# A change to a kernel

A Trainium2 kernel in raw Bass. Each change is traced through the code before it is run; then its result is given, and at the end why.

## The inputs

From the reference program:

~~~python
kernel_name = 'mk_early_fusion_embed_d2_tok_img768_r4_f2d255'
~~~

The reference program's inputs, by name, type and shape:

~~~text
x: float32 [4, 3, 512, 192]
x_txt: int32 [4, 128]
L0_tok_freq_bands: float32 [6]
L0_tok_W: float32 [192, 6912]
L0_txt_emb: float32 [8000, 192]
L0_txt_norm_w: float32 [2, 192]
L0_txt_in_proj_w: float32 [2, 192, 768]
L0_txt_conv_w: float32 [2, 384, 1, 4]
L0_txt_conv_b: float32 [2, 384]
L0_txt_x_proj_w: float32 [2, 384, 44]
L0_txt_dt_proj_w: float32 [2, 12, 384]
L0_txt_dt_proj_b: float32 [2, 384]
L0_txt_A_log: float32 [2, 384, 16]
L0_txt_D: float32 [2, 384]
L0_txt_out_proj_w: float32 [2, 384, 192]
L0_attn_w_qkv: float32 [576, 192]
L0_attn_b_qkv: float32 [576]
L0_attn_w_proj: float32 [192, 192]
L0_attn_b_proj: float32 [192]
L0_attn_projection: float32 [64, 16]
L0_ffn_Wqkv: float32 [192, 576]
L0_ffn_Wproj: float32 [192, 192]
L0_ffn_Wrouter: float32 [192, 8]
L0_ffn_W1: float32 [8, 192, 768]
L0_ffn_W2: float32 [8, 768, 192]
L0_ffn_ln1_g: float32 [192]
L0_ffn_ln1_b: float32 [192]
L0_ffn_ln2_g: float32 [192]
L0_ffn_ln2_b: float32 [192]
L1_attn_w_qkv: float32 [192, 576]
L1_attn_w_proj: float32 [192, 192]
L1_attn_b_proj: float32 [192]
L1_attn_fir_short_w: float32 [12, 16, 3]
L1_attn_fir_long_w: float32 [12, 16, 7]
L1_attn_mix: float32 [12, 12]
L1_attn_w_prune: float32 [192, 60]
L1_attn_b_prune: float32 [60]
L1_attn_w_g1: float32 [192, 192]
L1_attn_b_g1: float32 [192]
L1_attn_w_g2: float32 [192, 12]
L1_attn_b_g2: float32 [12]
L1_attn_w_id: float32 [192, 192]
L1_attn_id_static_logit: float32 [12]
L1_attn_w_idgate: float32 [192, 12]
L1_attn_b_idgate: float32 [12]
L1_ffn_gate_w: float32 [192, 8]
L1_ffn_gate_b: float32 [8]
L1_ffn_w1: float32 [8, 192, 768]
L1_ffn_b1: float32 [8, 768]
L1_ffn_w2: float32 [8, 768, 192]
L1_ffn_b2: float32 [8, 192]
~~~

## The kernel

This version passes the check below. Parts that the changes do not touch are left out, as marked.

~~~python
import math
from contextlib import ExitStack
import concourse.bass as bass
from concourse import mybir
F32 = mybir.dt.float32
I32 = mybir.dt.int32
BF16 = mybir.dt.bfloat16
ALU = mybir.AluOpType
ACT = mybir.ActivationFunctionType
AX = mybir.AxisListType
B = 4
NI = 512
NT = 128
N = NI + NT
P = 128
TB = N // P
TILES = B * TB
C = 192
CH = C // 2
# ... lines 20 to 25 left out
class InOrder:
    def __init__(self, eng, own, per_turn=0):
        self.eng, self.own, self.per_turn, self.base, self.n = eng, own, per_turn, 0, 0
    def turn(self, i, before=0):
        self.base, self.n = i * self.per_turn + before, 0
    def step(self, ins):
        ins.then_inc(self.own, 1)
        self.n += 1
        self.eng.wait_ge(self.own, self.base + self.n)
    def announce(self, ins, sem, value):
        ins.then_inc(sem, 1)
        self.eng.wait_ge(sem, value)
# ... lines 38 to 40 left out
    def sem_step(self):
        self.eng.sem_inc(self.own, 1)
# ... lines 43 to 51 left out
    def turn(self, i, before=0):
        assert before or self.n in (0, self.per_turn), (self.n, self.per_turn)
        self.base, self.n = i * self.per_turn + before, 0
    def restart(self, i, before=0):
# ... lines 56 to 77 left out
class Memory:
# ... lines 79 to 87 left out
    def sbuf(self, name, shape, dt=F32):
        return self.stack.enter_context(self.nc.sbuf_tensor(f"{self.stage}_{name}", shape, dt))
    def psum(self, name, shape, dt=F32):
        return self.stack.enter_context(self.nc.psum_tensor(f"{self.stage}_{name}", shape, dt))
# ... lines 92 to 94 left out
    def sems(self, *names):
        return [self.sem(n) for n in names]
# ... lines 97 to 105 left out
def image_embedding(nc, h, io):
    with Memory(nc, "img") as m:
# ... lines 108 to 117 left out
        (w_in, x_in0, x_in1, x_free, turns_ready, turns_free, rest_ready, folded_ready, rest_free,
         feat_ready, feat_free, out_ready, out_free, dve_own, pool_own) = m.sems(
            "w_in", "x_in0", "x_in1", "x_free", "turns_ready", "turns_free", "rest_ready", "folded_ready",
            "rest_free", "feat_ready", "feat_free", "out_ready", "out_free", "dve_own", "pool_own")
        x_in = [x_in0, x_in1]
        w_parts = m.sems("w_part0", "w_part1", "w_part2")
        KPART = KTILES // len(w_parts)
        with nc.Block() as block:
            @block.sync
            def _(sp):
                sp.dma_start(freq[:, :], io["freq"]).then_inc(w_in, 16)
                sp.dma_start(shift[:, :], io["sincos_shift"]).then_inc(w_in, 16)
                with sp.Fori(0, B // 2) as bb:
                    for half in range(2):
                        for c in range(JC):
                            n = half * JC + c
                            sp.wait_ge(x_free, bb * (2 * JC) + n + 1)
                            sp.dma_start(x[:, n % 2, :], io["x"][bass.ds(bb * (2 * JC) + n, 1)].rearrange("o p n -> p (o n)")).then_inc(x_in[n % 2], 16)
            @block.gpsimd
            def _(pool):
                pool.sem_inc(x_free, 2)
                pool.wait_ge(w_in, 2 * 16)
                with pool.Fori(0, B // 2) as bb:
                    for half in range(2):
                        for c in range(JC):
                            n = half * JC + c
                            pool.wait_ge(x_in[n % 2], bb * (16 * JC) + 16 * (n // 2 + 1))
# ... lines 145 to 150 left out
                            pool.sem_inc(x_free, 1)
            @block.vector
            def _(dve):
                own = InOrder(dve, dve_own, 2 * UNITS)
                dve.sem_inc(turns_free, 2)
# ... lines 156 to 159 left out
                with dve.Fori(0, B // 2) as bb:
                    own.turn(bb)
                    for half in range(2):
                        b = bb * 2 + half
                        for g in range(UNITS):
# ... lines 165 to 168 left out
                            own.announce(nc.vector.scalar_tensor_tensor(rest[:, g % 2, :], nearest[:, :], ROUND, turns[:, g % 2, :],
                                                                      ALU.subtract, ALU.subtract), rest_ready, at)
                            dve.sem_inc(turns_free, 1)
# ... lines 172 to 181 left out
            def _(act):
                act.sem_inc(rest_free, 2)
# ... lines 184 to 186 left out
                with act.Fori(0, B) as b:
                    for c in range(JC):
                        for f in range(BANDS):
# ... lines 190 to 193 left out
                            if c < JC - 1:
                                nc.scalar.activation(feat[:, g % 3, 0, :], rest[:, g % 2, :], ACT.Sin, scale=-TWO_PI)
                                ins = nc.scalar.activation(feat[:, g % 3, 1, :], folded[:, g % 2, :], ACT.Sin, scale=-TWO_PI,
                                                           bias=shift[:, 1:2])
                            else:
                                ins = nc.scalar.activation(feat[:, g % 3, 0, :], rest[:, g % 2, :], ACT.Sin, scale=-TWO_PI,
                                                           bias=shift[:, 0:1])
                            ins.then_inc(feat_ready, 1)
                            act.wait_ge(feat_ready, at)
                            act.sem_inc(rest_free, 1)
            @block.tensor
            def _(pe):
                pe.sem_inc(feat_free, 3)
                pe.sem_inc(out_free, 8)
                def batch(b, half):
# ... lines 209 to 222 left out
                    pe.sem_inc(out_ready, 1)
                with pe.Fori(0, B // 2) as bb:
                    for half in range(2):
                        batch(bb * 2 + half, half)
LAYERS = 2
VOCAB = 8000
DI = 2 * C
FT = DI // P
STATES = 16
RANK = C // STATES
BC = 2 * STATES
COPIED = 3 * BC
XD = COPIED + RANK
# ... lines 236 to 254 stand in the diff
        rms = m.sbuf("rms", [P, B])
        xn = m.sbuf("xn", [P, B, C])
        xnT = m.sbuf("xnT", [CH, 2, TXT])
        padded = m.sbuf("padded", [P, FT, B, TAPS - 1 + NT])
        conv = m.sbuf("conv", [P, FT, TXT])
        u = m.sbuf("u", [P, FT, TXT])
        gate = m.sbuf("gate", [P, FT, TXT])
        xdbl = m.sbuf("xdbl", [XD, TXT])
        stack = m.sbuf("stack", [COPIED, TXT], BF16)
        part1 = m.sbuf("part1", [COPIED, TXT], BF16)
        part2 = m.sbuf("part2", [COPIED, TXT], BF16)
        part_rest = m.sbuf("part_rest", [COPIED, TXT])
        delta = m.sbuf("delta", [P, FT, TXT])
        e = m.sbuf("e", [P, FT, TXT])
        w = m.sbuf("w", [P, FT, TXT])
        ln_w = m.sbuf("ln_w", [P, FT, TXT])
        lost = m.sbuf("lost", [P, FT, TXT])
        raw_delta = m.sbuf("raw_delta", [P, FT, TXT])
# ... lines 273 to 293 stand in the diff
            @block.sync
# ... lines 295 to 321 stand in the diff
                        pool.wait_ge(read_free, at)
                        pool.wait_ge(c_ready, at)
                        nc.gpsimd.tensor_tensor(read[:, n % 2, :, :], state[:, n % 2, :, :], wide(c_row[:, n % 2, :]),
                                                ALU.mult).then_inc(read_ready, 1)
            @block.vector
            def _(dve):
                own = InOrder(dve, dve_own)
                dve.wait_ge(ids_in, 16)
                own.step(nc.vector.tensor_copy(idf[:, :], ids[:, :]))
                own.step(nc.vector.tensor_scalar(neg[:, :], idf[:, :], 0.0, float(VOCAB), ALU.is_lt, ALU.mult))
                own.step(nc.vector.tensor_tensor(idf[:, :], idf[:, :], neg[:, :], ALU.add))
                own.step(nc.vector.tensor_scalar(idf[:, :], idf[:, :], 0.0, float(VOCAB - 1), ALU.max, ALU.min))
                nc.vector.tensor_copy(rows[:, :], idf[:, :]).then_inc(rows_ready, 1)
# ... lines 335 to 341 stand in the diff
                    for b in range(B):
                        x = h[:, b * TB + TB - 1, :]
                        own.step(nc.vector.tensor_tensor_reduce(out=squares[:, :], in0=x, in1=x, scale=1.0, scalar=0.0,
                                                                op0=ALU.mult, op1=ALU.add, accum_out=rms[:, b:b + 1]))
                    own.step(nc.vector.tensor_scalar(rms[:, :], rms[:, :], 1.0 / C, EPS, ALU.mult, ALU.add))
                    nc.vector.reciprocal(rms[:, :], rms[:, :]).then_inc(square_ready, 1)
# ... lines 348 to 354 stand in the diff
                    for k in range(2):
                        nc.vector.tensor_scalar(xnT[:, k, :], bank[0:CH, XNT + k, :], norm_w[:, k:k + 1], None, ALU.mult).then_inc(xnT_ready, 1)
                    dve.wait_ge(xz_taken, l * 2 * FT + FT)
                    for f in range(FT):
                        for k in range(TAPS):
                            src = padded[:, f, :, k:k + NT]
                            dst = conv[:, f, :].rearrange("p (b t) -> p b t", b=B)
                            tap = par[:, f, CONV_W + k:CONV_W + k + 1]
# ... lines 363 to 366 left out
                            else:
                                nc.vector.scalar_tensor_tensor(dst, src, tap, dst, ALU.mult, ALU.add).then_inc(conv_ready, 1)
                    dve.wait_ge(xd_psum, l + 1)
                    nc.vector.tensor_copy(xdbl[:, :], bank[0:XD, XDB, :]).then_inc(xd_ready, 1)
                    dve.wait_ge(xd_ready, l + 1)
                    parts = [stack[:, :], part1[:, :], part2[:, :]]
                    own.step(split_bf16(nc, own, xdbl[0:COPIED, :], parts, part_rest[:, :]))
                    for p in (1, 2):
                        rows_of = slice(p * BC, (p + 1) * BC)
                        nc.vector.tensor_copy(stack[rows_of, :], parts[p][rows_of, :]).then_inc(stack_ready, 1)
                    dve.wait_ge(dt_psum, l + 1)
                    for f in range(FT):
                        nc.vector.tensor_scalar(raw_delta[:, f, :], bank[:, DT + f, :], par[:, f, DT_B:DT_B + 1], None, ALU.add).then_inc(z_ready, 1)
# ... lines 380 to 406 stand in the diff
                                                                decay[:, n % 2, :, :].rearrange("p f n -> p (f n)"),
                                                                drive[:, :, :].rearrange("p f n -> p (f n)"), 0.0, ALU.mult, ALU.add),
                                   scanned, at + 2)
                    dve.wait_ge(read_free, l * STATES + STATES + 2)
                    for f in range(FT):
                        own.step(nc.vector.scalar_tensor_tensor(conv[:, f, :], u[:, f, :], par[:, f, SKIP:SKIP + 1], bank[:, Y + f, :],
                                                                ALU.mult, ALU.add))
                    own.announce(nc.vector.tensor_tensor(conv[:, :, :], conv[:, :, :], gate[:, :, :], ALU.mult), y_ready, l + 1)
                    dve.wait_ge(out_psum, l + 1)
# ... lines 416 to 419 left out
                    own.ended()
            @block.scalar
            def _(act):
                act.sem_inc(x_ready, 1)
                act.sem_inc(scanned, 2)
                own = InOrder(act, act_own, TXT_ACT_STEPS)
# ... lines 426 to 432 stand in the diff
                    for f in range(FT):
                        act.wait_ge(xz_psum, l * 2 * FT + f + 1)
                        nc.scalar.activation(padded[:, f, :, TAPS - 1:], bank[:, XR + f, :].rearrange("p (b t) -> p b t", b=B),
                                             ACT.Copy).then_inc(xz_taken, 1)
                    for f in range(FT):
                        act.wait_ge(xz_psum, l * 2 * FT + FT + f + 1)
                        nc.scalar.activation(gate[:, f, :], bank[:, RES + f, :], ACT.Silu).then_inc(xz_taken, 1)
                    for f in range(FT):
# ... lines 441 to 456 stand in the diff
                    own.ended()
# ... lines 458 to 467 stand in the diff
                            ins = nc.tensor.transpose(bank[0:CH, XNT + k, b * P:(b + 1) * P], xn[:, b, k * CH:(k + 1) * CH], ident[:, :])
                    ins.then_inc(xnT_psum, 1)
                    pe.wait_ge(xnT_ready, l * 2 + 2)
                    for f in range(2 * FT):
                        for k in range(2):
                            ins = nc.tensor.matmul(bank[:, XR + f, :], in_w[:, k, f * P:(f + 1) * P], xnT[:, k, :], start=(k == 0), stop=(k == 1))
                        ins.then_inc(xz_psum, 1)
                    for f in range(FT):
                        pe.wait_ge(u_ready, l * FT + f + 1)
                        ins = nc.tensor.matmul(bank[0:XD, XDB, :], xp_w[:, f, :], u[:, f, :], start=(f == 0), stop=(f == FT - 1))
                    ins.then_inc(xd_psum, 1)
                    pe.wait_ge(xd_ready, l + 1)
                    pe.wait_ge(xz_taken, l * 2 * FT + 2 * FT)
                    for f in range(FT):
                        ins = nc.tensor.matmul(bank[:, DT + f, :], dt_w[COPIED:, f * P:(f + 1) * P], xdbl[COPIED:, :], start=True, stop=True)
                    ins.then_inc(dt_psum, 1)
                    pe.wait_ge(stack_ready, l * 2 + 2)
                    pe.wait_ge(delta_ready, l + 1)
                    def b_and_c(n):
                        nc.tensor.matmul(bank[:, BN[n % 2], :], pick16[:, n, :], stack[:, :], start=True, stop=True)
                        nc.tensor.matmul(bank[:, CN[n % 2], :], pick16[:, STATES + n, :], stack[:, :], start=True, stop=True).then_inc(bc_psum, 1)
                    for n in range(2):
                        b_and_c(n)
                    for n in range(STATES):
                        pe.wait_ge(read_ready, l * STATES + n + 3)
                        if n + 2 < STATES:
                            b_and_c(n + 2)
                        for f in range(FT):
                            ins = nc.tensor.matmul(bank[:, Y + f, :], ident[:, :], read[:, n % 2, f, :], start=(n == 0), stop=(n == STATES - 1))
                        ins.then_inc(read_free, 1)
                    pe.wait_ge(y_ready, l + 1)
                    for b in range(B):
                        for f in range(FT):
# ... lines 501 to 510 stand in the diff
        self.mv = m.sbuf(f"{name}_mv", [P, TB, 2])
        self.rstd = m.sbuf(f"{name}_rstd", [P, TB])
        self.xn = m.sbuf(f"{name}_xn", [P, TB, C])
        self.xT = m.sbuf(f"{name}_xT", [CH + 1, 2, N])
        self.var_ready = m.sem(f"{name}_var")
        self.rstd_ready = m.sem(f"{name}_rstd")
        self.xn_ready = m.sem(f"{name}_xn")
        self.psum_ready = m.sem(f"{name}_psum")
        self.xT_ready = m.sem(f"{name}_xT")
def rows_of(k, bias=True):
    return slice(0, CH + 1 if bias and k == 1 else CH)
NARROW = 96
NORM_STEPS = 2 * TB + 2
def norm_rows(nc, dve, own, z, src, b, dst=None):
    dst = dst or (lambda s: z.xn[:, s, :])
# ... lines 526 to 535 left out
    for s in range(TB):
        nc.vector.tensor_scalar(dst(s), src(s), z.mv[:, s, 0:1], z.rstd[:, s:s + 1], ALU.subtract, ALU.mult).then_inc(z.xn_ready, 1)
# ... lines 538 to 548 left out
def copy_transposed(nc, bank, xT, ready, scale=None, shift=None):
    for k in range(2):
        for src, dst in ((bank[0:CH, k, :], xT[0:CH, k, 0:4 * P]), (bank[0:CH, 2, k * P:(k + 1) * P], xT[0:CH, k, 4 * P:])):
            if scale is None:
                ins = nc.scalar.activation(dst, src, ACT.Copy)
            else:
                ins = nc.scalar.activation(dst, src, ACT.Identity, scale=scale[:, k:k + 1], bias=shift[:, k:k + 1])
# ... lines 556 to 561 left out
def load(sp, pairs, sem):
    for dst, src in pairs:
        idx = tuple(slice(None) for _ in dst.shape)
# ... lines 565 to 567 left out
GH = H // 2
# ... lines 569 to 574 left out
def performer(nc, h, ident, io):
    with Memory(nc, "perf") as m:
# ... lines 577 to 591 left out
        (loaded, set_up, filled, taken, attn_ready, aT_psum, aT_ready, h_ready, dve_own) = m.sems(
            *"loaded set_up filled taken attn_ready aT_psum aT_ready h_ready dve_own".split())
# ... lines 594 to 597 left out
        with nc.Block() as block:
# ... lines 599 to 605 left out
            def _(dve):
                own = InOrder(dve, dve_own, NORM_STEPS + 2 * TB)
                ring = Ring(dve, banks, filled, taken, PERF_ITEMS)
                dve.sem_inc(taken, len(banks))
# ... lines 610 to 612 left out
                with dve.Fori(0, B) as b:
# ... lines 614 to 657 left out
            def _(act):
# ... lines 659 to 661 left out
                with act.Fori(0, B) as b:
# ... lines 663 to 668 left out
            def _(pe):
# ... lines 670 to 672 left out
                pe.wait_ge(z.xn_ready, TB)
                transpose_rows(nc, pe, lambda s, k: z.xn[:, s, k * CH:(k + 1) * CH], ident, bank, z.psum_ready)
                with pe.Fori(0, B) as b:
# ... lines 676 to 721 left out
                    pe.wait_ge(z.xn_ready, b * TB + 2 * TB)
# ... lines 723 to 737 left out
def attention_operands(nc, h, x1, v, qk_rows, ident, io):
    with Memory(nc, "qk") as m:
# ... lines 740 to 748 left out
        (loaded, set_up, filled, taken, stored, dve_own) = m.sems(*"loaded set_up filled taken stored dve_own".split())
        pairs = ((wqk, io["att_wqk"]), (wv, io["att_wv"]), (ln, io["att_ln"]))
        LOADED = 16 * len(pairs)
        with nc.Block() as block:
            @block.sync
            def _(sp):
                load(sp, pairs, loaded)
                with sp.Fori(0, B) as b:
                    sp.wait_ge(taken, b * QK_ITEMS + len(banks) + 8)
                    for half in range(2):
                        dst = qk_rows[bass.ds(b * 2 * PARTS, 2 * PARTS), half * CH:(half + 1) * CH, :]
# ... lines 760 to 765 left out
            def _(dve):
                own = InOrder(dve, dve_own, 2 * NORM_STEPS + 1 + 8 * 3)
                ring = Ring(dve, banks, filled, taken, QK_ITEMS)
                dve.sem_inc(taken, len(banks))
                dve.sem_inc(stored, 32)
                dve.wait_ge(loaded, LOADED)
                dve.wait_ge(set_up, 1)
                def norms(b, n):
                    norm_rows(nc, dve, own, z0, lambda s: h[:, b * TB + s, :], n, lambda s: x1[:, b * TB + s, :])
                    dve.wait_ge(z0.xn_ready, n * TB + TB)
# ... lines 776 to 778 left out
                with dve.Fori(0, B) as b:
# ... lines 780 to 798 left out
            def _(act):
                act.wait_ge(loaded, LOADED)
                with act.Fori(0, B + 1) as n:
# ... lines 802 to 806 left out
            def _(pe):
                ring = Ring(pe, banks, filled, taken, QK_ITEMS)
                pe.wait_ge(loaded, LOADED)
                pe.wait_ge(z.xn_ready, TB)
                transpose_rows(nc, pe, lambda s, k: z.xn[:, s, k * CH:(k + 1) * CH], ident, bank, z.psum_ready)
                with pe.Fori(0, B) as b:
# ... lines 813 to 828 left out
                    pe.wait_ge(z.xn_ready, b * TB + 2 * TB)
# ... lines 830 to 838 left out
def softmax_attention(nc, x1, v, qk_rows, ident, io):
    with Memory(nc, "att") as m:
# ... lines 841 to 854 left out
        (loaded, set_up, filled, taken, exp_filled, exp_taken, out_filled, out_taken, placed_ready, v_ready, lot_used, ones_ready, dve_own) = m.sems(
            *"loaded set_up filled taken exp_filled exp_taken out_filled out_taken placed_ready v_ready lot_used ones_ready dve_own".split())
        lot_in = m.sems(*(f"lot_in{i}" for i in range(LOTS)))
# ... lines 858 to 862 left out
        with nc.Block() as block:
            @block.sync
            def _(sp):
                load(sp, ((wp, io["att_wp"]),), loaded)
                with sp.Fori(0, B) as b:
                    for lot in range(LOTS):
                        heads = slice(lot * LOT, (lot + 1) * LOT)
                        sp.wait_ge(lot_used, b * LOTS + lot + 1)
                        for i, buf in enumerate((q, k)):
                            for at, pair in enumerate(STACK):
                                src = qk_rows[bass.ds((b * 2 + i) * PARTS + pair[i], 1), lot * LOT * D:(lot + 1) * LOT * D, :]
# ... lines 874 to 880 left out
            def _(dve):
                own = InOrder(dve, dve_own, H * 4)
                ring = Ring(dve, banks, filled, taken, MAX_ITEMS)
                outs = Ring(dve, out_banks, out_filled, out_taken, OUT_ITEMS)
                dve.sem_inc(taken, len(banks))
                dve.sem_inc(out_taken, len(out_banks))
# ... lines 887 to 904 left out
                def take_values(b):
                    nc.vector.tensor_scalar(vb[:, :, :], v[:, bass.ds(b * TB, TB), :, :].rearrange("p s h c -> p s (h c)"), 1.0, None,
# ... lines 907 to 923 left out
                with dve.Fori(0, B - 1) as b:
# ... lines 925 to 936 left out
            def _(act):
                ring = Ring(act, exp_banks, exp_filled, exp_taken, EXP_ITEMS)
                act.sem_inc(exp_taken, len(exp_banks))
                def turn(b, i, old, new):
                    for t in range(TB):
                        if t == ROWS_AT and exists(i, 1, old, new):
# ... lines 943 to 945 left out
                            nc.scalar.activation(q[ROWS:ALL_ROWS, head, 0:4 * P], got[:, 0, :], ACT.Copy)
                            ring.take(nc.scalar.activation(q[ROWS:ALL_ROWS, head, 4 * P:], got[:, 1, 0:P], ACT.Copy))
                        if exists(i, MAX_LAG, old, new):
                            head = (i - MAX_LAG) % H
                            slot = ring.get()
                            ring.take(nc.scalar.activation(halves(probs[:, head % 2, t, :]), two(slot), ACT.Exp, scale=float(D) ** -0.5))
                def transposed():
                    for half in range(2):
                        slot = ring.get()
                        nc.scalar.activation(aT[:, half, 0:4 * P], bank[0:CH, slot, :], ACT.Copy)
                        ring.take(nc.scalar.activation(aT[:, half, 4 * P:], bank[0:CH, slot + 1, 0:P], ACT.Copy))
# ... lines 957 to 968 left out
            def _(pe):
# ... lines 970 to 972 left out
                pe.sem_inc(lot_used, LOTS)
# ... lines 974 to 1004 left out
                def turn(b, i, old, new):
# ... lines 1006 to 1022 left out
                    if v_head is not None and v_head % LOT == LOT - 1:
                        pe.wait_ge(out_filled, outs.base + outs.n)
                        pe.sem_inc(lot_used, 1)
# ... lines 1026 to 1067 left out
def route_tokens(nc, name, k, src, share, table, x_rows, weights, weights_in, ident, ln, io):
    slots = slots_for(k)
    with Memory(nc, f"{name}_route") as m:
# ... lines 1071 to 1074 left out
        before = m.sbuf("before", [P, E, E])
# ... lines 1076 to 1099 left out
        (loaded, set_up, blank_in, home_ready, logits_psum, gap_ready, exp_ready, chosen_ready, counted, where_ready,
         kept, copied, pool_own, scattered, dve_own, router_step) = m.sems(*(
# ... lines 1102 to 1109 left out
        with nc.Block() as block:
            @block.sync
            def _(sp):
                load(sp, pairs, loaded)
                sp.dma_start(x_rows, io[f"{name}_blank"]).then_inc(blank_in, 16)
                for dst, src in weights:
                    sp.dma_start(dst, src).then_inc(weights_in, 16)
            @block.gpsimd
            def _(pool):
                fill(nc, pool, set_up, ((ones[:, :], 1.0), (z.xT[CH:CH + 1, :, :], 1.0)))
                pool.sem_inc(kept, 1)
                with pool.Fori(0, B) as b:
                    pool.wait_ge(z.xn_ready, b * TB + TB)
                    pool.sem_inc(pool_own, 1)
                    nc.gpsimd.tensor_copy(xn[:, bass.ds(b * TB, TB), 0:C], z.xn[:, :, :]).then_inc(copied, 1)
                    pool.wait_ge(copied, b + 1)
                    pool.wait_ge(z.psum_ready, b + 1)
                    pool.sem_inc(kept, 1)
                pool.wait_ge(blank_in, 16)
                pool.wait_ge(where_ready, 1)
                for j in range(k):
                    pool.wait_ge(home_ready, j + 1)
                    pool.sem_inc(pool_own, 1)
# ... lines 1133 to 1204 left out
            def _(act):
# ... lines 1206 to 1210 left out
                if k == 2:
                    act.wait_ge(gap_ready, 1)
                    nc.scalar.activation(share[:, 1, :], share[:, 1, :], ACT.Exp).then_inc(exp_ready, 1)
            @block.tensor
            def _(pe):
                pe.wait_ge(loaded, LOADED)
                pe.wait_ge(set_up, 2)
                with pe.Fori(0, B) as b:
                    pe.wait_ge(z.xn_ready, b * TB + TB)
# ... lines 1220 to 1233 left out
def run_slots(nc, name, k, table, x_rows, y_rows, w1, w2, b2, weights_in, ident, ln):
    slots = slots_for(k)
    rows = CH if k == 2 else CH + 1
    with Memory(nc, f"{name}_slots") as m:
# ... lines 1238 to 1246 left out
        (ones_ready, staged, dest_ready, pool_own, wide_ready, xT_psum, xT_ready, up_psum, hT_ready, y_psum, y_ready) = m.sems(
            *"ones_ready staged dest_ready pool_own wide_ready xT_psum xT_ready up_psum hT_ready y_psum y_ready".split())
        x_in = m.sems("x_in0", "x_in1")
        y_stored = m.sems("y_stored0", "y_stored1")
# ... lines 1251 to 1268 left out
        with nc.Block() as block:
            @block.sync
            def _(sp):
                def turn(i, c, p, exists):
                    if exists(0) and exists(2):
                        sp.wait_ge(xT_psum, i + 1)
                        sp.wait_ge(staged, i + 1)
                        sp.dma_start(x[:, c, :], by_slot(x_rows, i + 2)).then_inc(x_in[c], 16)
                for c in range(2):
                    sp.dma_start(x[:, c, :], by_slot(x_rows, c)).then_inc(x_in[c], 16)
                turns(sp, turn)
            @block.gpsimd
            def _(pool):
                nc.gpsimd.memset(xT[CH:CH + 1, :, :, :], 1.0).then_inc(ones_ready, 1)
                def turn(i, c, p, exists):
                    if exists(-1):
                        pool.wait_ge(y_ready, i + 1)
                        pool.wait_ge(dest_ready, i)
                        pool.sem_inc(pool_own, 1)
# ... lines 1288 to 1293 left out
            def _(dve):
                dve.sem_inc(y_ready, 1)
# ... lines 1296 to 1299 left out
                def turn(i, c, p, exists):
# ... lines 1301 to 1313 left out
                    if exists(-1):
# ... lines 1315 to 1321 left out
                        else:
                            bias = b2[:, bass.ds(preceding[c], 1), :].rearrange("p o c -> p (o c)")
                            ins = nc.vector.tensor_tensor(y[:, 1 - c, :], bank[:, OUT, 0:C], bias, ALU.add)
                        ins.then_inc(y_ready, 1)
                dve.wait_ge(*weights_in)
# ... lines 1327 to 1350 left out
            def _(pe):
                def transpose_x(i, c, p):
                    pe.wait_ge(x_in[c], p * 16 + 16)
# ... lines 1354 to 1383 left out
                pe.wait_ge(*weights_in)
# ... lines 1385 to 1387 left out
def combine(nc, name, k, h, x1, share, y_rows):
    with Memory(nc, f"{name}_combine") as m:
        found = m.sbuf("found", [P, B, k, TB, C])
        base_ready, scaled, added = m.sems("base_ready", "scaled", "added")
        found_in = m.sems(*(f"found_in{b}" for b in range(B)))
        with nc.Block() as block:
# ... lines 1394 to 1424 left out
            def _(act):
                if k == 2:
                    for b in range(B):
                        act.wait_ge(found_in[b], 16 * k)
                        for s in range(TB):
                            t = b * TB + s
                            nc.scalar.activation(found[:, b, 0, s, :], found[:, b, 0, s, :], ACT.Copy, scale=share[:, 0, t:t + 1]).then_inc(scaled, 1)
def experts(nc, h, x1, ident, io, top2):
# ... lines 1433 to 1436 left out
    with Memory(nc, name) as m:
# ... lines 1438 to 1443 left out
        weights_in, ln_in = m.sems("weights_in", "ln_in")
# ... lines 1445 to 1456 left out
CK = 16
# ... lines 1458 to 1468 left out
def mix_paths(nc, h, part, delta_weight, kq, k_rows, v_rows, ident, io):
    with Memory(nc, "mix") as m:
# ... lines 1471 to 1500 left out
        (loaded, set_up, mixer_ready, static_ready, filled, taken, act_filled, act_taken, norm2_ready, norm_ready, unit_ready,
         side_ready, dyn_ready, gap_ready, exp_ready, fir_ready, gate_raw, gate_ready, rows_stored, part_ready,
         dve_own) = m.sems(*(
# ... lines 1504 to 1515 left out
        with nc.Block() as block:
            @block.sync
            def _(sp):
                load(sp, pairs, loaded)
                with sp.Fori(0, B) as b:
                    sp.wait_ge(unit_ready, b + 1)
                    sp.wait_ge(taken, b * MIX_ITEMS + len(banks) + 4 + TB)
                    for dram, buf in ((k_rows, unit[:, :, :]), (v_rows, kv[:, :, C:])):
                        sp.dma_start(dram[bass.ds(b * N, N), :].rearrange("(s p) c -> p s c", p=P), buf).then_inc(rows_stored, 16)
                sp.wait_ge(rows_stored, 32 * B + 32)
            @block.gpsimd
            def _(pool):
                pool.sem_inc(rows_stored, 32)
                fill(nc, pool, set_up, ((vT[:, :, 0:PAD], 0.0), (z.xT[CH:CH + 1, :, :], 1.0), (hidden[CH:CH + 1, :, :], 1.0)))
            @block.vector
            def _(dve):
                setup = InOrder(dve, mixer_ready)
                dve.sem_inc(taken, len(banks))
                dve.sem_inc(part_ready, 1)
# ... lines 1535 to 1621 left out
            def _(act):
                ring = Ring(act, act_banks, act_filled, act_taken, 4)
                act.sem_inc(act_taken, len(act_banks))
# ... lines 1625 to 1629 left out
                with act.Fori(0, B) as b:
# ... lines 1631 to 1639 left out
                    nc.scalar.activation(weights[:, :, :, :], weights[:, :, :, :], ACT.Exp).then_inc(exp_ready, 1)
# ... lines 1641 to 1648 left out
            def _(pe):
# ... lines 1650 to 1660 left out
                pe.wait_ge(z.xn_ready, TB)
                transpose_rows(nc, pe, lambda s, k: z.xn[:, s, k * CH:(k + 1) * CH], ident, bank, z.psum_ready)
                with pe.Fori(0, B) as b:
# ... lines 1664 to 1687 left out
                    pe.wait_ge(z.xn_ready, b * TB + 2 * TB)
# ... lines 1689 to 1712 left out
def chunk_products(nc, kq, grams, reads, keys, values, k_rows, v_rows, mask, upto, g_dram, tt_dram):
    GROUPS = STREAMS * NC // EACH
    with Memory(nc, "gram") as m:
# ... lines 1716 to 1720 left out
        (rows_in, even_ready, odd_ready, filled, taken, stored, a_in, zeroed, solved, back, dve_own, pool_own) = m.sems(
            *"rows_in even_ready odd_ready filled taken stored a_in zeroed solved back dve_own pool_own".split())
        with nc.Block() as block:
# ... lines 1724 to 1730 left out
            def solve(compute, own, eng, e0, e1):
# ... lines 1732 to 1735 left out
                for j in range(CK - 1):
                    shape = [GH * GROUPS, j + 1, e1 - e0, CK - 1 - j]
# ... lines 1738 to 1816 left out
def delta_rule(nc, kq, tt, reads, keys, values, o_rows, mask):
    with Memory(nc, "delta") as m:
# ... lines 1819 to 1824 left out
        (blocks_dve, blocks_pool, zeroed, ks_psum, resid_ready, u_psum, u_ready, s_psum, s_ready, o_psum, o_taken,
         o_stored) = m.sems(*("blocks_dve blocks_pool zeroed ks_psum resid_ready u_psum u_ready s_psum s_ready "
# ... lines 1827 to 1837 left out
        with nc.Block() as block:
# ... lines 1839 to 1860 left out
            def _(dve):
# ... lines 1862 to 1865 left out
                def chunk(step, c, more):
# ... lines 1867 to 1869 left out
                    for z in range(2):
                        dve.wait_ge(u_psum, step * 2 + z + 1)
                        nc.vector.tensor_copy(update[:, z, 0:B, :], own_columns(U + z)).then_inc(u_ready, 1)
# ... lines 1873 to 1890 left out
            def _(act):
                act.sem_inc(o_taken, 2)
                with act.Fori(0, NC // 2) as cc:
                    for c in range(2):
                        step = cc * 2 + c
                        for z in range(2):
                            at = step * 2 + z + 1
                            act.wait_ge(o_psum, at)
                            nc.scalar.activation(values[:, part(z), step, :], own_columns(O + z), ACT.Copy).then_inc(o_taken, 1)
            @block.tensor
            def _(pe):
# ... lines 1902 to 1908 left out
                with pe.Fori(0, NC // 2) as cc:
                    for c in range(2):
# ... lines 1911 to 1919 left out
                        for z in range(2):
                            at = step * 2 + z + 1
                            pe.wait_ge(u_ready, at)
# ... lines 1923 to 1930 left out
def project_paths(nc, h, part, delta_weight, o_rows, ident, io):
    with Memory(nc, "proj") as m:
        delta = m.sbuf("delta", [P, TILES, C])
# ... lines 1934 to 1938 left out
        (loaded, set_up, scaled, context_ready, cT_psum, cT_ready, filled, taken) = m.sems(
# ... lines 1940 to 1942 left out
        with nc.Block() as block:
# ... lines 1944 to 1953 left out
            def _(dve):
                ring = Ring(dve, banks, filled, taken, TB)
                dve.sem_inc(taken, len(banks))
# ... lines 1957 to 2071 left out
    def biased(w, bias, columns=0):
# ... lines 2073 to 2081 left out
    a["txt_par"] = tiles(np.concatenate([i["L0_txt_conv_w"][:, :, 0], i["L0_txt_conv_b"][..., None], i["L0_txt_dt_proj_b"][..., None],
                                         i["L0_txt_A_log"], i["L0_txt_D"][..., None]], -1))
    w = i["L0_txt_x_proj_w"]
    a["x_proj"] = tiles(np.concatenate([w[..., RANK:]] * 3 + [w[..., :RANK]], -1))
    a["dt_proj"] = i["L0_txt_dt_proj_w"]
    a["out_proj"] = tiles(i["L0_txt_out_proj_w"])
# ... lines 2088 to 2147 left out
    io = {k: nc.dram_tensor(f"in_{k}", v.shape, mybir.dt.from_np(v.dtype), kind="ExternalInput").ap()
          for k, v in arrays.items()}
# ... lines 2150 to 2153 left out
~~~

## The check

Each version is built for the chip and then run in the instruction-level simulator with its race detector on. The run must end, and the outputs must be finite and agree with the reference within bounds. A version can fail by a data race, a semaphore race, a deadlock, NaN or inf, wrong values, a read of memory that it has not written, or a refusal by the build. The simulator fills memory that was never written with NaN and refuses most reads of bytes that still belong to an earlier tile. The race detector takes semaphore waits and drains, with what follows from them, as order. Queue order serves between TensorE's matmuls and transposes, except in the row-tile case below; on another engine it does not order a compute instruction's write after an earlier compute instruction's read, whatever the distance. It also counts as data races, when nothing orders them, two engines on one PSUM bank and 32-partition quadrant, reads included; two matmuls from different row tiles of one tiling mode into one bank and quadrant; and two Pool instructions in which different Q7 cores both read or both write the same 16 partitions, the cores being counted from each operand's start partition. A wait on an engine's compute instruction covers its earlier compute instructions. Most reads of SBUF or PSUM bytes last written under another tensor's name are refused, padding included.

## Change 1, to the kernel above

~~~diff
--- before.py
+++ after.py
@@ -236,19 +236,18 @@
 TAPS = 4
 CONV_W, CONV_B, DT_B, A_LOG, SKIP, PARAMS = 0, 4, 5, 6, 22, 23
 TXT = B * NT
-NO_PAST = 200.0
 def text_embedding(nc, h, ident, io):
     with Memory(nc, "txt") as m:
         ids = m.sbuf("ids", [P, B], I32)
         idf = m.sbuf("idf", [P, B])
         neg = m.sbuf("neg", [P, B])
         rows = m.sbuf("rows", [P, B], I32)
-        in_w = m.sbuf("in_w", [CH, 2, 2 * DI])
-        norm_w = m.sbuf("norm_w", [CH, 2])
-        par = m.sbuf("par", [P, FT, PARAMS])
-        xp_w = m.sbuf("xp_w", [P, FT, XD])
-        dt_w = m.sbuf("dt_w", [XD, DI])
-        out_w = m.sbuf("out_w", [P, FT, C])
+        layer_in_w = m.sbuf("in_w", [CH, LAYERS, 2, 2 * DI])
+        layer_norm_w = m.sbuf("norm_w", [CH, LAYERS, 2])
+        layer_par = m.sbuf("par", [P, LAYERS, FT, PARAMS])
+        layer_xp_w = m.sbuf("xp_w", [P, LAYERS, FT, XD])
+        layer_dt_w = m.sbuf("dt_w", [XD, LAYERS, DI])
+        layer_out_w = m.sbuf("out_w", [P, LAYERS, FT, C])
         pick = m.sbuf("pick", [COPIED, BC, P])
         pick16 = m.sbuf("pick16", [COPIED, BC, P], BF16)
         squares = m.sbuf("squares", [P, C])
@@ -273,21 +272,22 @@
         du = m.sbuf("du", [P, FT, TXT])
         decay_rate = m.sbuf("decay_rate", [P, FT, STATES])
         decay = m.sbuf("decay", [P, 2, FT, TXT])
-        exponent = m.sbuf("exponent", [P, 2, FT, TXT])
         drive = m.sbuf("drive", [P, FT, TXT])
         state = m.sbuf("state", [P, 2, FT, TXT])
         read = m.sbuf("read", [P, 2, FT, TXT])
         c_row = m.sbuf("c_row", [P, 2, TXT])
         bank = m.psum("bank", [P, 8, 512])
         XNT, XR, RES, XDB, DT, BN, CN, Y, OUT = 0, 2, 5, 0, 5, (0, 1), (5, 6), 2, 0
-        (ids_in, fixed_in, weights_in, weights_free, rows_ready, x_in, padding, xn_ready, xnT_psum, xnT_ready, xz_psum,
-         xz_taken, conv_ready, u_ready, xd_psum, xd_ready, dt_psum, e_ready, rate_ready, delta_ready, exponent_ready,
+        weights_in = m.sems(*(f"weights_in{l}" for l in range(LAYERS)))
+        WEIGHTS = 16 * 6
+        (ids_in, fixed_in, rows_ready, x_in, padding, xn_ready, xnT_psum, xnT_ready, xz_psum,
+         xz_taken, conv_ready, u_ready, xd_psum, xd_ready, dt_psum, e_ready, delta_ready,
          decay_ready, scanned, c_ready, bc_psum, stack_ready, pick_ready, read_ready, read_free, y_ready, out_psum, x_ready,
-         dve_own, act_own, square_ready, root_ready, a_log_ready, z_ready, w_ready, ln_ready) = m.sems(*(
-            "ids_in fixed_in weights_in weights_free rows_ready x_in padding xn_ready xnT_psum xnT_ready xz_psum "
-            "xz_taken conv_ready u_ready xd_psum xd_ready dt_psum e_ready rate_ready delta_ready exponent_ready "
+         dve_own, act_own, square_ready, root_ready, a_log_ready, z_ready, ln_ready) = m.sems(*(
+            "ids_in fixed_in rows_ready x_in padding xn_ready xnT_psum xnT_ready xz_psum "
+            "xz_taken conv_ready u_ready xd_psum xd_ready dt_psum e_ready delta_ready "
             "decay_ready scanned c_ready bc_psum stack_ready pick_ready read_ready read_free y_ready out_psum x_ready "
-            "dve_own act_own square_ready root_ready a_log_ready z_ready w_ready ln_ready").split())
+            "dve_own act_own square_ready root_ready a_log_ready z_ready ln_ready").split())
         def wide(ap):
             return ap.rearrange("p (o n) -> p o n", o=1).to_broadcast([P, FT, TXT])
         with nc.Block() as block:
@@ -295,27 +295,22 @@
             def _(sp):
                 sp.dma_start(ids[:, :], io["ids"]).then_inc(ids_in, 16)
                 sp.dma_start(pick[:, :, :], io["pick"]).then_inc(fixed_in, 16)
-                with sp.Fori(0, LAYERS) as l:
-                    sp.wait_ge(weights_free, l + 1)
-                    for dst, name in ((in_w, "in_proj"), (norm_w, "norm_w"), (par, "txt_par"), (xp_w, "x_proj"),
-                                      (dt_w, "dt_proj"), (out_w, "out_proj")):
-                        src = io[name][bass.ds(l, 1)]
-                        if len(src.shape) == 4:
-                            sp.dma_start(dst[:, :, :], src.rearrange("o p a b -> p (o a) b")).then_inc(weights_in, 16)
-                        else:
-                            dst = dst[COPIED:, :] if name == "dt_proj" else dst[:, :]
-                            sp.dma_start(dst, src.rearrange("o p a -> p (o a)")).then_inc(weights_in, 16)
+                for l in range(LAYERS):
+                    for dst, name in ((layer_in_w[:, l, :, :], "in_proj"), (layer_norm_w[:, l, :], "norm_w"), (layer_par[:, l, :, :], "txt_par"),
+                                      (layer_xp_w[:, l, :, :], "x_proj"), (layer_dt_w[COPIED:, l, :], "dt_proj"),
+                                      (layer_out_w[:, l, :, :], "out_proj")):
+                        sp.dma_start(dst, io[name][l]).then_inc(weights_in[l], 16)
             @block.gpsimd
             def _(pool):
                 nc.gpsimd.memset(padded[:, :, :, :], 0.0).then_inc(padding, 1)
-                nc.gpsimd.memset(exponent[:, :, :, :], NO_PAST).then_inc(padding, 1)
+                nc.gpsimd.memset(decay[:, :, :, :], 0.0).then_inc(padding, 1)
                 pool.sem_inc(read_ready, 2)
                 pool.wait_ge(padding, 2)
                 pool.wait_ge(rows_ready, 1)
                 for b in range(B):
                     nc.gpsimd.indirect_dma_start(out=h[:, b * TB + TB - 1, :], out_offset=None, in_=io["emb"],
                                                  in_offset=bass.IndirectOffsetOnAxis(ap=rows[:, b:b + 1], axis=0)).then_inc(x_in, 16)
-                with pool.Fori(0, LAYERS) as l:
+                for l in range(LAYERS):
                     for n in range(STATES):
                         at = l * STATES + n + 1
                         pool.wait_ge(scanned, at + 2)
@@ -335,7 +330,8 @@
                 before = own.n
                 own = InOrder(dve, dve_own, TXT_DVE_STEPS)
                 dve.wait_ge(x_in, 16 * B)
-                with dve.Fori(0, LAYERS) as l:
+                for l in range(LAYERS):
+                    norm_w, par = layer_norm_w[:, l, :], layer_par[:, l, :, :]
                     own.turn(l)
                     own.base = own.base + before
                     dve.wait_ge(x_ready, l * B + 1)
@@ -348,7 +344,7 @@
                     dve.wait_ge(root_ready, l + 1)
                     for b in range(B):
                         nc.vector.tensor_scalar(xn[:, b, :], h[:, b * TB + TB - 1, :], rms[:, b:b + 1], None, ALU.mult).then_inc(xn_ready, 1)
-                    dve.wait_ge(weights_in, l * 96 + 96)
+                    dve.wait_ge(weights_in[l], WEIGHTS)
                     nc.vector.tensor_scalar(par[:, :, A_LOG:A_LOG + STATES], par[:, :, A_LOG:A_LOG + STATES], 88.7, None,
                                             ALU.min).then_inc(a_log_ready, 1)
                     dve.wait_ge(xnT_psum, l + 1)
@@ -380,27 +376,17 @@
                     dve.wait_ge(z_ready, l * FT + FT)
                     own.step(nc.vector.tensor_scalar(delta[:, :, :], raw_delta[:, :, :], 0.0, None, ALU.max))
                     dve.wait_ge(e_ready, l + 1)
-                    own.announce(nc.vector.tensor_scalar(w[:, :, :], e[:, :, :], 1.0, None, ALU.add), w_ready, l + 1)
+                    own.step(nc.vector.tensor_scalar(w[:, :, :], e[:, :, :], 1.0, None, ALU.add))
                     own.step(nc.vector.scalar_tensor_tensor(lost[:, :, :], w[:, :, :], -1.0, e[:, :, :], ALU.add, ALU.subtract))
                     own.step(nc.vector.tensor_tensor(delta[:, :, :], delta[:, :, :], lost[:, :, :], ALU.subtract))
                     dve.wait_ge(ln_ready, l + 1)
                     own.announce(nc.vector.tensor_tensor(delta[:, :, :], delta[:, :, :], ln_w[:, :, :], ALU.add), delta_ready, l + 1)
                     dve.wait_ge(u_ready, l * FT + FT)
                     own.step(nc.vector.tensor_tensor(du[:, :, :], delta[:, :, :], u[:, :, :], ALU.mult))
-                    def exponents(n):
-                        if n >= 2:
-                            dve.wait_ge(decay_ready, l * STATES + n - 1)
-                        for f in range(FT):
-                            later = [a.rearrange("p (b t) -> p b t", b=B)[:, :, 1:] for a in (exponent[:, n % 2, f, :], delta[:, f, :])]
-                            nc.vector.tensor_scalar(later[0], later[1], decay_rate[:, f, n:n + 1], NO_PAST, ALU.mult, ALU.min).then_inc(exponent_ready, 1)
-                    dve.wait_ge(rate_ready, l + 1)
-                    exponents(0)
                     for n in range(STATES):
                         at = l * STATES + n + 1
                         dve.wait_ge(bc_psum, at)
                         own.step(nc.vector.tensor_tensor(drive[:, :, :], du[:, :, :], wide(bank[:, BN[n % 2], :]), ALU.mult))
-                        if n + 1 < STATES:
-                            exponents(n + 1)
                         dve.wait_ge(decay_ready, at)
                         dve.wait_ge(read_ready, at)
                         own.announce(nc.vector.tensor_tensor_scan(state[:, n % 2, :, :].rearrange("p f n -> p (f n)"),
@@ -426,7 +412,8 @@
                 act.wait_ge(padding, 2)
                 act.wait_ge(fixed_in, 16)
                 nc.scalar.activation(pick16[:, :, :], pick[:, :, :], ACT.Copy).then_inc(pick_ready, 1)
-                with act.Fori(0, LAYERS) as l:
+                for l in range(LAYERS):
+                    par = layer_par[:, l, :, :]
                     own.turn(l)
                     act.wait_ge(square_ready, l + 1)
                     nc.scalar.activation(rms[:, :], rms[:, :], ACT.Sqrt).then_inc(root_ready, 1)
@@ -441,16 +428,19 @@
                         act.wait_ge(conv_ready, l * FT + f + 1)
                         nc.scalar.activation(u[:, f, :], conv[:, f, :], ACT.Silu, bias=par[:, f, CONV_B:CONV_B + 1]).then_inc(u_ready, 1)
                     act.wait_ge(a_log_ready, l + 1)
-                    own.announce(nc.scalar.activation(decay_rate[:, :, :], par[:, :, A_LOG:A_LOG + STATES], ACT.Exp), rate_ready, l + 1)
+                    own.step(nc.scalar.activation(decay_rate[:, :, :], par[:, :, A_LOG:A_LOG + STATES], ACT.Exp))
+                    own.step(nc.scalar.activation(decay_rate[:, :, :], decay_rate[:, :, :], ACT.Copy, scale=-1.0))
                     act.wait_ge(z_ready, l * FT + FT)
                     own.step(nc.scalar.activation(e[:, :, :], raw_delta[:, :, :], ACT.Abs))
                     own.announce(nc.scalar.activation(e[:, :, :], e[:, :, :], ACT.Exp, scale=-1.0), e_ready, l + 1)
-                    act.wait_ge(w_ready, l + 1)
-                    nc.scalar.activation(ln_w[:, :, :], w[:, :, :], ACT.Ln).then_inc(ln_ready, 1)
+                    nc.scalar.activation(ln_w[:, :, :], e[:, :, :], ACT.Ln, bias=1.0).then_inc(ln_ready, 1)
+                    act.wait_ge(delta_ready, l + 1)
                     for n in range(STATES):
                         act.wait_ge(scanned, l * STATES + n + 1)
-                        act.wait_ge(exponent_ready, (l * STATES + n + 1) * FT)
-                        nc.scalar.activation(decay[:, n % 2, :, :], exponent[:, n % 2, :, :], ACT.Exp, scale=-1.0).then_inc(decay_ready, 1)
+                        for f in range(FT):
+                            later = [a.rearrange("p (b t) -> p b t", b=B)[:, :, 1:] for a in (decay[:, n % 2, f, :], delta[:, f, :])]
+                            ins = nc.scalar.activation(later[0], later[1], ACT.Exp, scale=decay_rate[:, f, n:n + 1])
+                        ins.then_inc(decay_ready, 1)
                         act.wait_ge(bc_psum, l * STATES + n + 1)
                         act.wait_ge(read_ready, l * STATES + n + 1)
                         nc.scalar.activation(c_row[:, n % 2, :], bank[:, CN[n % 2], :], ACT.Copy).then_inc(c_ready, 1)
@@ -458,10 +448,10 @@
             @block.tensor
             def _(pe):
                 pe.sem_inc(read_free, 2)
-                pe.sem_inc(weights_free, 1)
                 pe.wait_ge(pick_ready, 1)
-                with pe.Fori(0, LAYERS) as l:
-                    pe.wait_ge(weights_in, l * 96 + 96)
+                for l in range(LAYERS):
+                    in_w, xp_w, dt_w, out_w = layer_in_w[:, l, :, :], layer_xp_w[:, l, :, :], layer_dt_w[:, l, :], layer_out_w[:, l, :, :]
+                    pe.wait_ge(weights_in[l], WEIGHTS)
                     for b in range(B):
                         pe.wait_ge(xn_ready, l * B + b + 1)
                         for k in range(2):
@@ -501,10 +491,8 @@
                             ins = nc.tensor.matmul(bank[:, OUT + b // 2, (b % 2) * C:(b % 2 + 1) * C], conv[:, f, b * P:(b + 1) * P],
                                                    out_w[:, f, :], start=(f == 0), stop=(f == FT - 1))
                     ins.then_inc(out_psum, 1)
-                    pe.wait_ge(out_psum, l + 1)
-                    pe.sem_inc(weights_free, 1)
-TXT_DVE_STEPS = 41
-TXT_ACT_STEPS = 1
+TXT_DVE_STEPS = 42
+TXT_ACT_STEPS = 3
 class Normed:
     def __init__(self, m, name):
         self.stats = m.sbuf(f"{name}_stats", [P, TB, 6])
~~~

### Trace

**1. The diff, hunk by hunk.**
- Constants and allocations: `NO_PAST` goes. Six weight tensors gain a `LAYERS` axis in dim 1.
- `exponent` goes. `weights_in` becomes two semaphores, with `WEIGHTS = 96`. `weights_free`, `rate_ready`, `exponent_ready` and `w_ready` go.
- SP: a Python loop issues 6 DMAs per layer onto `weights_in[l]`.
- Pool: the memset of `exponent` becomes a memset of `decay` to 0.0. The loop is unrolled.
- DVE: the loop is unrolled, with per-layer views `norm_w` and `par`. It waits on `weights_in[l]`, `w` uses `own.step`, and `exponents` goes.
- ACT: the loop is unrolled. `decay_rate` is made and negated, `Ln` reads `e` with `bias=1.0`, and there is a `delta_ready` wait. Three Exps per state use `scale=decay_rate[:, f, n:n+1]`.
- PE: the loop is unrolled with weight views. The trailing `out_psum` wait and the `weights_free` increment go.
- Step constants: 41 to 42 and 1 to 3.

**2. Space and names.** The weights grow per partition by 6144 (`in_w`), 8, 276 (`par`), 1296 (`xp_w`, with XD = 108), 1536 and 2304 bytes, 11564 in all. `exponent` frees 2·3·512·4 = 12288, so the total falls by 724 bytes. Both lists of semaphore names match word for word: nine, then eight, then the unchanged row, then seven. No printed line still uses a removed name.

**3. Weight DMAs.** For l = 1, `layer_in_w[:, 1, :, :]` is [96, 2, 768] and `io["in_proj"][1]` drops the leading axis that `bass.ds(l, 1)` kept, giving the same [p, a, b]. `norm_w` is [96, 2] against [p, a]. `layer_dt_w[COPIED:, l, :]` is [12, 384], rows 96 to 107. PE reads `dt_w[COPIED:, ...]`, exactly those rows. Indexing a view again already appears in `parts[p][rows_of, :]`.

Does a wait see too few increments? Six DMAs give 96 on each semaphore, and the only waits are for the full 96. The Trainium skill's DMA page warns about partial counts with shared semaphores; at the full total every piece has landed. Each tensor's layer 0 and layer 1 bytes are disjoint (`par`: 0–275 and 276–551), so layer 1's DMA may run beside layer 0's compute and beside the in-place `ALU.min` on `par`.

**4. Who orders ACT's reads of `par`?** `CONV_B` is read after `conv_ready`, which DVE increments after its own `weights_in[l]` wait. `A_LOG` is read after `a_log_ready`. Both are covered.

**5. Step counts.** On ACT the old count of 1 was the Abs step; announces do not count. Now there are Exp, Copy and Abs: 3. On DVE one announce became a step: 42. With l = 1 the bases are 3 on ACT and 42 + `before` on DVE, so each wait has its exact value.

**6. `decay_rate`.** Exp writes it and `own.step` waits. The in-place Copy with scale −1.0 follows and waits too. A_log is capped at 88.7, so the Exp stays finite near 3.3e38. The loop's scale operands therefore read finished values. That matters, since the skill's VectorE page says that a ScalarE result used as the next op's scale is stale without a semaphore.

Can layer 1's Exp overwrite `decay_rate` under layer 0's readers on the same ACT queue? Queue order does not count there. The last readers precede `decay_ready` = 16. DVE waits for that before scan 16 and later increments `square_ready`, and ACT waits `square_ready >= 2` at the top of layer 1. The chain holds.

**7. Softplus.** `e` is announced and waited, then `Ln(e, bias=1.0)` runs. The skill gives func(scale·in + bias) as one fused add with one rounding, so the argument is the same rounded 1 + e that DVE puts in `w`. `lost` still corrects that rounding. DVE only reads `e` meanwhile.

Is `ln_w` rewritten in layer 1 under DVE's read? DVE's `delta_ready` announce covers the read, and ACT waits on it at once in layer 0. `e` is rewritten only after `z_ready >= 6`. DVE passed `ln_ready` and its own steps on `e` before those increments.

A float bias of 1.0 on `Ln` is legal for the engine by the page. How the builder supplies the constant is not printed, and that stays a small risk.

**8. `decay` contents.** Pool zeros all of it, and ACT waits `padding >= 2` before its loop. ACT writes `[:, :, 1:]` of each [P, 4, 128] view, so columns 0, 128, 256 and 384 of every f stay zero, and the scan restarts there. Before, exp(−200) gave zero as well. For t ≥ 1 the value is exp(−rate·delta), as before apart from the clamp at 200, below which exp is zero in fp32 anyway. DVE's read of the zero columns is ordered through `padding`, then ACT, then `decay_ready`.

**9. `decay` slots.** ACT adds 2 to `scanned`. At l = 0, n = 0 and n = 1 the waits are for 1 and 2, met at once. At n = 2 the wait is for 3, met by scan 0, the last reader of slot 0. At n = 15 the wait is for 16, met by scan 13. At l = 1, n = 0 the wait is for 17, met by scan n = 14 of layer 0, slot 0's last reader. Only the third Exp increments `decay_ready`; a wait on it covers the earlier two, and the totals are 16 and 32, matching `at`.

**10. `delta`.** ACT waits `delta_ready >= l + 1` before reading. Layer 1's first DVE write of `delta` comes after DVE's scan n = 15, which waited for `decay_ready` 16 and so for every ACT read. This closes the new cross-engine write after read.

**11. Deadlock.** ACT gives `ln_ready` before it waits for `delta_ready`; DVE needs only `ln_ready` there. PE needs `delta_ready` for `b_and_c(0)` and `b_and_c(1)`. ACT then makes decay 0 without PE. At n = 2, ACT needs scan 0, which needs `bc_psum` 1, decay 0 and `read_ready` 1, all available. Pool's read 0 needs `scanned` 3 and `c_ready` 1, and ACT gives c_row 0 before it reaches n = 2. There is no cycle.

**12. PSUM after the removed PE wait.** Layer 1's transposes write banks 0 and 1 after `xn_ready` from layer 1, which DVE gives after waiting `out_psum` and consuming the output. PE's own write after write is in queue order. Banks 0/1 and 5/6 in the state loop are rewritten only after `read_ready` n + 3, which implies the `drive` read and, through `c_ready`, ACT's copy. The lines that add the output to `h` are left out but unchanged.

**13. Weighing.** No fault stands. The riskiest new access is ACT's direct read of `delta` and `decay_rate` in the state loop. It is closed by `act.wait_ge(delta_ready, l + 1)`, the two `own.step` calls, and DVE's `dve.wait_ge(decay_ready, at)`. The remaining doubt is the constant bias of 1.0 and the unprinted lines. The forecast is a pass.

Verdict before the run: it passes the check (chance of passing: 88 in 100).

### Result

The version produced NaN or inf.

~~~text
NonfiniteError: dt.float32@txt_delta_set+1:[[1536, 128], [128, 4], [1, 127]]_scaled_and_biased has 25837 nonfinite elements, 39.734559547244096%
~~~

## Trying a fix

The message names the scaled input of an activation on `delta`: offset 1, shape 128 by 4 by 127, so `later[1]` at f = 0. Of 65024 products 25837 are not finite. The cap 88.7 lets `decay_rate` reach about -3.33e38, finite itself, but fp32 ends near 3.40e38, so a `delta` above about 1.02 overflows `scale * in`. In the old code DVE's `ALU.mult, ALU.min` with `NO_PAST` turned that overflow into 200 before ACT read it. The direct Exp with `scale=decay_rate[:, f, n:n+1]` lost that bound. Step 8 weighed the clamp only by the Exp's result. A repair must keep the product finite. Lowering the one A_log cap to 80 bounds the rate at 5.5e34 for all states and layers; restoring the clamp would undo the change.

~~~diff
--- before.py
+++ after.py
@@ -346,5 +346,5 @@
                         nc.vector.tensor_scalar(xn[:, b, :], h[:, b * TB + TB - 1, :], rms[:, b:b + 1], None, ALU.mult).then_inc(xn_ready, 1)
                     dve.wait_ge(weights_in[l], WEIGHTS)
-                    nc.vector.tensor_scalar(par[:, :, A_LOG:A_LOG + STATES], par[:, :, A_LOG:A_LOG + STATES], 88.7, None,
+                    nc.vector.tensor_scalar(par[:, :, A_LOG:A_LOG + STATES], par[:, :, A_LOG:A_LOG + STATES], 80.0, None,
                                             ALU.min).then_inc(a_log_ready, 1)
                     dve.wait_ge(xnT_psum, l + 1)
~~~

With A_log at most 80, the product stays finite for every `delta` below about 6100, and its Exp still gives zero for a capped rate unless `delta` is below about 2e-33. No count, wait or size changes. The risks are inputs whose `delta` leaves that range, and a later fault that the early stop hid, for example in the unprinted lines. Ordinary projected values should stay well inside, so a pass is likely. Chance of passing: 85 in 100.

The patched version passed the check.

The run confirms that lowering the cap ends the overflow on these inputs; the patched version was not run on a chip. The patch removes the overflow on these inputs without new order or buffers, and keeps the direct Exp on ACT; on a chip the decays were likely right without it. It gives up rates for A_log between 80 and 88.7, and does not restore the bound that `NO_PAST` set for any `delta`: above about 6100 the product can overflow again. No other printed place needs the same mend.

## Why change 1 failed

In this check the scaled input of an activation must be finite, not only its result; the message supplies this rule. `NO_PAST` protected these lines by bounding what DVE wrote before ACT scaled it by −1.0. The Trainium skill's page "ScalarE: Activation LUTs" says that exp turns −Inf, after the affine, into 0 (measured), the decay wanted. A chip would likely give right values here, so only the checker objects (not run).

The trace in hindsight. Step 8 is where it went wrong: "as before apart from the clamp at 200, below which exp is zero in fp32 anyway". It judged only the output of Exp and never formed the product that enters the function. Step 6 had the needed number, a rate "finite near 3.3e38", and stopped at the rate itself. Multiplying it by a softplus `delta` of 2 already exceeds 3.4e38, and the check lists "NaN or inf" as a failure. The printed cap of 88.7 together with the removed `NO_PAST` showed this risk before the run, though the values of the inputs are not printed.

Step 13 then said that no fault stands and named the constant bias of 1.0 on `Ln` and the unprinted lines as the remaining doubt. The message does not concern that bias, and the patched version passed with it in place. Step 6 also widened the page that it cites: the stale `scale` operand measured there was an accumulator output, not any ScalarE result. The two `own.step` waits are right all the same.

To carry over. When a multiply followed by a clamp on VectorE is folded into the scale of a ScalarE activation, bound scale·in + bias in fp32 from the operands' caps, since this check refuses an overflow there even where the function's result at infinity would be right.
